# A change to a kernel

A Trainium2 kernel in raw Bass. Each change is traced through the code before it is run; then its result is given, and at the end why.

## The inputs

From the reference program:

~~~python
kernel_name = 'mk_gps_d2_gnn_r8_1b6e70'
~~~

The reference program's inputs, by name, type and shape:

~~~text
x: float32 [2500, 256]
src: int32 [42500]
dst: int32 [42500]
edge_type_8: int32 [42500]
L0_gnn_basis: float32 [4, 256, 256]
L0_gnn_comp: float32 [8, 4]
L0_gnn_loop_weight: float32 [256, 256]
L0_gnn_bias_param: float32 [256]
L0_mix_Wqkv: float32 [768, 256]
L0_mix_bqkv: float32 [768]
L0_mix_Wproj: float32 [256, 256]
L0_mix_bproj: float32 [256]
L0_mix_temperature: float32 [1, 8, 1, 1]
L0_ffn_gate_w: float32 [256, 8]
L0_ffn_gate_b: float32 [8]
L0_ffn_W1: float32 [8, 256, 512]
L0_ffn_b1: float32 [8, 512]
L0_ffn_W2: float32 [8, 512, 256]
L0_ffn_b2: float32 [8, 256]
L1_gnn_W: float32 [8, 256, 64]
L1_gnn_a: float32 [8, 128]
L1_gnn_Wo: float32 [512, 256]
L1_gnn_bo: float32 [256]
L1_mix_Wq: float32 [256, 256]
L1_mix_Wkv: float32 [512, 256]
L1_mix_Wproj: float32 [256, 256]
L1_mix_bproj: float32 [256]
L1_ffn_Wr: float32 [256, 8]
L1_ffn_br: float32 [8]
L1_ffn_W1: float32 [8, 256, 256]
L1_ffn_b1: float32 [8, 256]
L1_ffn_g1: float32 [8, 256]
L1_ffn_be1: float32 [8, 256]
L1_ffn_m1: float32 [8, 256]
L1_ffn_v1: float32 [8, 256]
L1_ffn_W2: float32 [8, 256, 256]
L1_ffn_b2: float32 [8, 256]
L1_ffn_g2: float32 [8, 256]
L1_ffn_be2: float32 [8, 256]
L1_ffn_m2: float32 [8, 256]
L1_ffn_v2: float32 [8, 256]
L1_ffn_Wo: float32 [8, 256, 256]
L1_ffn_bo: float32 [8, 256]
~~~

## The kernel

This version passes the check below. Parts that the changes do not touch are left out, as marked.

~~~python
from contextlib import ExitStack, contextmanager
import concourse.bass as bass
from concourse import mybir
F32 = mybir.dt.float32
F16 = mybir.dt.float16
I32 = mybir.dt.int32
ALU = mybir.AluOpType
ACT = mybir.ActivationFunctionType
AX = mybir.AxisListType.X
ds = bass.ds
P = 128
N = 2500
T = -(-N // P)
NP = T * P
LAST = N - (T - 1) * P
D = 256
K = D // P
E = 42500
EP, EC = 125, 340
assert EP * EC == E
R = 8
NB = 4
CB = EC // T
CW = CB + CB % 2
H = 8
DH = D // H
SUP = 2
UN = 6
NSUP = (E + T * (SUP * P - 1)) // (SUP * P)
NSUP = -(-NSUP // UN) * UN
NSLOT = NSUP * SUP
LN_EPS = 1e-5
# ... lines 33 to 35 left out
GT = 4
NG = T // GT
class Link:
    def __init__(self, eng, sem):
        self.eng, self.sem, self.base, self.k = eng, sem, 0, 0
    def inc(self, ins):
        ins.then_inc(self.sem, 1)
        self.k += 1
    def __call__(self, ins):
        self.inc(ins)
        self.eng.wait_ge(self.sem, self.base + self.k)
# ... lines 47 to 53 left out
        self.base, self.k = start + n * per, 0
def hold(eng, sem, value, held):
    eng.wait_ge(sem, value)
    eng.sem_inc(held, 1)
class Store:
    pass
def tensors(nc, ctx):
    def sb(name, shape, dt=F32):
        return ctx.enter_context(nc.sbuf_tensor(name, shape, dt))
    def ps(name, shape, dt=F32):
        return ctx.enter_context(nc.psum_tensor(name, shape, dt))
    sems = []
    def sem(name):
        sems.append(nc.alloc_semaphore(name))
        return sems[-1]
    @ctx.callback
    def _():
        nc.clear_and_free_semaphores(sems)
        nc.all_engine_barrier()
    return sb, ps, sem
def layernorm_stats(dve, link, st, stats, mean, var, taken=False):
    if not taken:
        with link.loop(T, 1) as t:
            link.inc(dve.bn_stats(stats[:, ds(t * 6, 6)], st.x[:, ds(t * D, D)]))
        dve.wait_ge(link.sem, link.base + link.k)
    s = stats[:, :].rearrange("p (t c) -> p t c", c=6)
    link.inc(dve.tensor_tensor(mean[:, :], s[:, :, 1], s[:, :, 4], ALU.add))
    link.inc(dve.tensor_tensor(s[:, :, 0], s[:, :, 1], s[:, :, 4], ALU.subtract))
    link(dve.tensor_tensor(var[:, :], s[:, :, 2], s[:, :, 5], ALU.add))
    link.inc(dve.tensor_scalar(mean[:, :], mean[:, :], 0.5, None, ALU.mult))
    link.inc(dve.tensor_scalar(var[:, :], var[:, :], 1.0 / D, LN_EPS, ALU.mult, ALU.add))
# ... lines 85 to 91 stand in the diff
        dst_i = sb("dst_i", [EP, EC], I32)
        src_i = sb("src_i", [EP, EC], I32)
# ... lines 94 to 114 stand in the diff
        rstd = sb("rstd", [P, T])
        xn = sb("xn", [P, 3, D])
        xT = sb("xT", [P, XR, D])
        loop_p = sb("loop_p", [P, 2, D])
        basis = sb("basis", [P, NB, K, D])
        comp = sb("comp", [P, R * NB])
# ... lines 121 to 135 stand in the diff
        rstd_ready = sem("rstd_ready")
        centered = sem("centered")
        xn_ready = sem("xn_ready")
# ... lines 139 to 141 left out
        lv_ready = sem("lv_ready")
        qk_ready = sem("qk_ready")
# ... lines 144 to 183 stand in the diff
                if XR <= t < 2 * XR:
                    sp.wait_ge(xT_stored[t - XR], 16)
                    sp.dma_start(st.xT_f[:, t - XR], st.xT_table[(t - XR) * P:(t - XR + 1) * P, :]).then_inc(st.xT_in[t - XR], 16)
            for r in range(XR):
                sp.wait_ge(xT_stored[r], 16 * (T // XR))
            sp.wait_ge(basis_in, 16 * (NB + 2))
# ... lines 190 to 242 stand in the diff
            link.inc(dve.tensor_scalar(src_i[:, :], e_i[:, :], 11, None, ALU.logical_shift_right))
# ... lines 244 to 300 stand in the diff
                    act.wait_ge(lv_ready, t - XR + 1)
                    act.wait_ge(qk_ready, t - XR + 1)
# ... lines 303 to 317 stand in the diff
            act.wait_ge(v1_made, 1)
            for t in range(T):
# ... lines 320 to 328 left out
                nc.scalar.copy(v1_t[:, :, t * (DH + 1):t * (DH + 1) + DH], p_lv[:, t % 2, D:].rearrange("p (h e) -> p h e", h=H))
                nc.scalar.copy(loop_p[:, t % 2], p_lv[:, t % 2, 0:D]).then_inc(lv_used, 1)
                act.wait_ge(qk_ready, t + 1)
# ... lines 332 to 338 stand in the diff
                    pe.wait_ge(xT_ready, t - 1)
# ... lines 340 to 354 stand in the diff
                for out, w, used, ready in ((p_lv, w_lv, lv_used, lv_ready), (p_qk, w_qk, qk_used, qk_ready)):
                    if t >= 2:
# ... lines 357 to 360 left out
def front0(nc, io, st):
    with ExitStack() as ctx:
        sb, ps, sem = tensors(nc, ctx)
# ... lines 364 to 377 left out
        dv = sem("dv1")
# ... lines 379 to 383 left out
        h_copied = sem("h_copied")
        h_stored = [sem(f"h_stored{u}") for u in range(2)]
# ... lines 386 to 391 stand in the diff
        @block.sync
        def _(sp):
            def load(t):
                sp.wait_ge(h_ready, 4 * (t - XR + 1))
                sp.dma_start(xT[:, t % XR], st.xT_table[t * P:(t + 1) * P, :]).then_inc(xT_in[t % XR], 16)
            for t in range(T):
                sp.wait_ge(h_copied, 4 * (t + 1))
                sp.dma_start(st.h_table[t * P:(t + 1) * P, :], h_out[:, t % 2]).then_inc(h_stored[t % 2], 16)
                if t + XR < T:
# ... lines 401 to 406 stand in the diff
            dve.memset(zero[:, :], 0.0).then_inc(zeroed, 1)
            def hots(g, u):
                if g >= 2:
                    dve.wait_ge(hot_used, g - 1)
                wide = [EP, P, CW]
# ... lines 412 to 418 left out
            def squares(t):
                part = qk_t[:, :, t * DH:(t + 1) * DH]
                link(dve.tensor_tensor(sq_t, part, part, ALU.mult))
                link(dve.tensor_reduce(st.nrm[:, :].rearrange("p (g t) -> p g t", g=2 * H)[:, :, t:t + 1], sq_t, AX, ALU.add))
            for t in range(T):
                hots(t, t % 2)
# ... lines 425 to 430 stand in the diff
            scale = float(DH) ** 0.25
# ... lines 432 to 453 left out
        def _(act):
            for t in range(T):
                if t >= 2:
                    act.wait_ge(h_stored[t % 2], 16 * (t // 2))
                for q in range(4):
                    act.wait_ge(h_ready, 4 * t + q + 1)
                    nc.scalar.copy(h_out[:, t % 2, q * 512:(q + 1) * 512], p_h[:, q]).then_inc(h_copied, 1)
            act.wait_ge(ss_ready, 1)
            nc.scalar.activation(st.nrm[:, :], st.nrm[:, :], ACT.Sqrt).then_inc(nrm_ready, 1)
# ... lines 463 to 497 left out
def mix0_and_gather(nc, io, st):
    RING = 6
    BF16 = mybir.dt.bfloat16
    with ExitStack() as ctx:
        sb, ps, sem = tensors(nc, ctx)
# ... lines 503 to 525 left out
        dv = sem("dv2")
        consts = sem("consts2")
# ... lines 528 to 552 left out
        block = ctx.enter_context(nc.Block())
# ... lines 554 to 566 left out
        def _(sp):
            sp.dma_start(st.w_p0[:, :, :], io["wproj0"].rearrange("(k p) o -> p k o", p=P)).then_inc(st.w_in0, 16)
            sp.dma_start(st.b_a0[:, :], io["L0_mix_bproj"].partition_broadcast(P)).then_inc(st.w_in0, 16)
            sp.dma_start(st.b_b0[:, :], io["L0_gnn_bias_param"].partition_broadcast(P)).then_inc(st.w_in0, 16)
            sp.dma_start(st.w_g0[:, :, :], io["L0_ffn_gate_w"].rearrange("(k p) o -> p k o", p=P)).then_inc(st.w_g0_in, 16)
            sp.dma_start(st.b_g0[:, :], io["L0_ffn_gate_b"].partition_broadcast(P)).then_inc(st.w_g0_in, 16)
        @block.gpsimd
        def _(pool):
            for s in range(NBATCH):
                r = s % RING
                if s >= RING:
                    pool.wait_ge(agg_done, GR * (s - RING + 1))
                for j in range(BATCH):
                    at = s * BATCH + j
                    pool.indirect_dma_start(rows[:, r, j], None, st.h_rows,
                                            bass.IndirectOffsetOnAxis(ap=st.row_rel[:, at:at + 1], axis=0)).then_inc(gathered[r], 16)
        @block.vector
        def _(dve):
# ... lines 585 to 599 left out
            for k in range(3):
                part = slice(k * DH, (k + 1) * DH)
                for c in range(2):
                    link.inc(dve.tensor_copy(turn_b[part, c * DH:(c + 1) * DH], st.ident[part, part]))
            dve.wait_ge(dv, link.base + link.k)
# ... lines 605 to 612 left out
            dve.sem_inc(consts, 1)
            def one_hot(s):
                dve.tensor_tensor(oh[:, s % RING], st.iota[:, :].unsqueeze(1).broadcast_to([P, BATCH, P]),
                                  st.dloc[:, s * BATCH:(s + 1) * BATCH].unsqueeze(2).broadcast_to([P, BATCH, P]),
                                  ALU.is_equal).then_inc(oh_ready, 1)
# ... lines 618 to 702 left out
            for p in range(PAIRS):
                keys(HG * p)
                if p:
                    s = kv_batch(p, SEAM)
                    tiles = tiles_of(s)
                    divide(BL * p - 1)
                    sums(s, tiles)
                for m in range(HG):
                    s = kv_batch(p, m)
                    tiles = None if s is None else tiles_of(s)
# ... lines 713 to 718 left out
                for g in range(BL):
                    q = BL * p + g
                    for c in range(CH):
                        s = y_batch(p, g, c)
                        tiles = None if s is None else tiles_of(s)
# ... lines 724 to 904 left out
def out0(nc, io, st):
    NO = 4
    with ExitStack() as ctx:
        sb, ps, sem = tensors(nc, ctx)
# ... lines 909 to 911 left out
        p_t = ps("p_t0", [P, 2, 512])
        p_o = ps("p_o0", [P, NO, 512])
        w_in = st.w_in0
        dv = sem("dv3")
# ... lines 916 to 920 left out
        block = ctx.enter_context(nc.Block())
# ... lines 922 to 984 left out
        sb, ps, sem = tensors(nc, ctx)
        mean = sb("mean_m", [P, T])
        sd = sb("sd_m", [P, T])
        rstd = sb("rstd_m", [P, T])
# ... lines 989 to 999 left out
        upper = sb("upper_m", [P, P])
        ones = sb("ones_m", [P, P])
# ... lines 1002 to 1007 left out
        count = sb("count_m", [P, NE])
        blocks_i = sb("blocks_i_m", [P, NE], I32)
        blocks = sb("blocks_m", [P, NE])
        cum = sb("cum_m", [P, NE])
        base = sb("base_m", [P, NE])
# ... lines 1013 to 1016 left out
        hi = sb("hi_m", [P, NCH])
        lo = sb("lo_m", [P, NCH])
# ... lines 1019 to 1023 left out
        after = sb("after_m", [1, NBM, NE])
        owner = sb("owner_m", [1, NBM])
        p_t = ps("p_t_m", [P, 2, 512])
# ... lines 1027 to 1030 left out
        w_in = st.w_g0_in
        dv = sem("dv_m")
        made = sem("made_m")
        consts = sem("consts_m")
        x_kept = sem("x_kept")
        xn_kept = sem("xn_kept")
        var_ready = sem("var_ready_m")
        sd_ready = sem("sd_ready_m")
        xn_ready = sem("xn_ready_m")
# ... lines 1040 to 1045 left out
        counted = sem("counted_m")
        hot_ready = sem("hot_ready_m")
        inverted = sem("inverted_m")
        block = ctx.enter_context(nc.Block())
        NCONST = 8
# ... lines 1051 to 1171 left out
        def _(act):
            act.wait_ge(var_ready, 1)
            nc.scalar.activation(sd[:, :], sd[:, :], ACT.Sqrt).then_inc(sd_ready, 1)
            for q in range(T // 2):
                act.wait_ge(transposed, q + 1)
                if q > 1:
                    act.wait_ge(gated, 2 * (q - 1))
                nc.scalar.copy(xT[:, q % 2], p_t[:, q % 2]).then_inc(xT_ready, 1)
            act.wait_ge(lg_ready, 1)
            nc.scalar.activation(lg[:, :, :], lg[:, :, :], ACT.Exp).then_inc(ex_ready, 1)
# ... lines 1182 to 1219 left out
        sb, ps, sem = tensors(nc, ctx)
# ... lines 1221 to 1228 left out
        p_t = ps("p_tg", [P, 2, 512])
# ... lines 1230 to 1241 left out
        block = ctx.enter_context(nc.Block())
# ... lines 1243 to 1262 left out
        def _(sp):
            sp.wait_ge(scattered, 16 * NBM)
            for g in range(NBLK):
                sp.dma_start(st.x[:, g * BT * D:(g + 1) * BT * D].rearrange("p (t d) -> p t d", d=D),
                             st.x_acc[g * BT * P:(g + 1) * BT * P, :].rearrange("(t p) d -> p t d", p=P)).then_inc(st.x_back[g], 16)
# ... lines 1268 to 1363 left out
        sb, ps, sem = tensors(nc, ctx)
        stats = sb("stats1", [P, T * 6])
        mean = sb("mean1", [P, T])
        sd = sb("sd1", [P, T])
        rstd = sb("rstd1", [P, T])
# ... lines 1369 to 1385 left out
        ones = sb("ones1", [2 * H, P])
# ... lines 1387 to 1391 left out
        p_t = ps("p_t1", [P, 2, 512])
# ... lines 1393 to 1395 left out
        p_c = ps("p_c1", [P, 2, 512])
        w_in = sem("w_in1")
        dv = sem("dv_front1")
        var_ready = sem("var_ready1")
        sd_ready = sem("sd_ready1")
        wa_ready = sem("wa_ready1")
        xn_ready = sem("xn_ready1")
# ... lines 1403 to 1419 left out
        spread = sem("spread1")
# ... lines 1421 to 1427 left out
        block = ctx.enter_context(nc.Block())
# ... lines 1429 to 1449 left out
        def _(pool):
            pool.memset(st.acc[:, :], 0.0).then_inc(acc_cleared, 1)
            pool.wait_ge(acc_cleared, 1)
# ... lines 1453 to 1464 left out
            def norm(t):
                if t >= 2:
                    dve.wait_ge(transposed, t - 1)
                dve.tensor_scalar(xn[:, t % 2], st.x[:, t * D:(t + 1) * D], mean[:, t:t + 1], rstd[:, t:t + 1],
                                  ALU.subtract, ALU.mult).then_inc(xn_ready, 1)
# ... lines 1470 to 1635 left out
        sb, ps, sem = tensors(nc, ctx)
# ... lines 1637 to 1648 left out
        dv = sem("dv_z")
        sum_ready = sem("sum_ready")
        ln_ready = sem("ln_ready")
        block = ctx.enter_context(nc.Block())
# ... lines 1653 to 1699 left out
        def _(act):
            wide = act.value_load(st.wide_flag[0:1, 0:1], min_val=0, max_val=1)
            with act.If(wide > 0):
                act.wait_ge(sum_ready, 1)
                nc.scalar.activation(zsum[:, :], zsum[:, :], ACT.Ln).then_inc(ln_ready, 1)
# ... lines 1705 to 1727 left out
        sb, ps, sem = tensors(nc, ctx)
# ... lines 1729 to 1741 left out
        dv = sem("dv_g")
# ... lines 1743 to 1756 left out
        block = ctx.enter_context(nc.Block())
        @block.gpsimd
        def _(pool):
            for s in range(NBATCH):
                r = s % RING
                if s >= RING:
                    pool.wait_ge(agg_done, GR * (s - RING + 1))
                for j in range(BATCH):
                    at = s * BATCH + j
                    pool.indirect_dma_start(rows[:, r, j], None, st.g_table,
                                            bass.IndirectOffsetOnAxis(ap=st.row_src[:, at:at + 1], axis=0)).then_inc(gathered[r], 16)
        @block.sync
        def _(sp):
            for s in range(NBATCH):
                if s >= NR:
                    sp.wait_ge(ohT_ready, s - NR + 1)
                if s == 8:
                    sp.dma_start(st.w_o1[:, :, :], io["L1_gnn_Wo"].rearrange("(k p) o -> p k o", p=P)).then_inc(st.w_in1, 16)
                    sp.dma_start(st.w_p1[:, :, :], io["wproj1"].rearrange("(k p) o -> p k o", p=P)).then_inc(st.w_in1, 16)
                    sp.dma_start(st.b_o1[:, :], io["L1_gnn_bo"].partition_broadcast(P)).then_inc(st.w_in1, 16)
                    sp.dma_start(st.b_p1[:, :], io["L1_mix_bproj"].partition_broadcast(P)).then_inc(st.w_in1, 16)
                sp.dma_start(where[:, s % NR], st.d_table[s * BATCH:(s + 1) * BATCH, :].partition_broadcast(P)).then_inc(where_in[s % NR], 16)
# ... lines 1779 to 1913 left out
def out1(nc, io, st):
    with ExitStack() as ctx:
        sb, ps, sem = tensors(nc, ctx)
# ... lines 1917 to 1925 left out
        p_t = ps("p_to", [P, 2, 512])
        p_m = ps("p_mo", [P, 2, 512])
        p_s = ps("p_so", [P, 2, 512])
        p_o = ps("p_oo", [P, 2, 512])
        w_in = st.w_in1
        dv = sem("dvo")
# ... lines 1932 to 1946 left out
        block = ctx.enter_context(nc.Block())
        @block.sync
        def _(sp):
            sp.dma_start(st.w_g[:, :, :], io["L1_ffn_Wr"].rearrange("(k p) o -> p k o", p=P)).then_inc(st.par_in, 16)
            sp.dma_start(st.b_g[:, :], io["L1_ffn_br"].partition_broadcast(P)).then_inc(st.par_in, 16)
            sp.dma_start(st.bo[:, :], io["L1_ffn_bo"]).then_inc(st.par_in, 16)
            for n in PARS:
                sp.dma_start(st.par[n][:, :], io["ffn_" + n]).then_inc(st.par_in, 16)
            for e in range(NE):
                for w, name in ((st.f1, "L1_ffn_W1"), (st.f2, "L1_ffn_W2"), (st.f3, "L1_ffn_Wo")):
                    sp.dma_start(w[:, e], io[name][e].rearrange("(k p) o -> p k o", p=P)).then_inc(st.ffn_w_in[e], 16)
# ... lines 1958 to 2101 left out
def ffn1(nc, io, st):
    with ExitStack() as ctx:
        sb, ps, sem = tensors(nc, ctx)
        par = st.par
        mean = sb("mean_f", [P, T])
        sd = sb("sd_f", [P, T])
        rstd = sb("rstd_f", [P, T])
# ... lines 2109 to 2118 left out
        dv = sem("dv_ffn")
        var_ready = sem("var_ready_f")
        sd_ready = sem("sd_ready_f")
# ... lines 2122 to 2124 left out
        xn_ready = sem("xn_ready_f")
# ... lines 2126 to 2143 left out
        block = ctx.enter_context(nc.Block())
# ... lines 2145 to 2157 left out
        def _(sp):
            for g in range(NBLK - 1):
                sp.wait_ge(y_used, (NE + 1) * (g + 1))
                sp.dma_start(io["out"][g * BT * P:(g + 1) * BT * P, :].rearrange("(t p) d -> p t d", p=P),
                             st.x[:, g * BT * D:(g + 1) * BT * D].rearrange("p (t d) -> p t d", d=D)).then_inc(x_out, 16)
            for j in range(BT):
                t = (NBLK - 1) * BT + j
                r = rows(STEPS - 1, j)
                sp.wait_ge(x_end, j + 1)
                sp.dma_start(io["out"][t * P:t * P + r, :], st.x[0:r, t * D:(t + 1) * D]).then_inc(x_out, 16)
            sp.wait_ge(x_out, 16 * (NBLK - 1 + BT))
        @block.vector
        def _(dve):
# ... lines 2171 to 2173 left out
            def norm(t):
                if t >= 2:
                    dve.wait_ge(turned, t - 1)
                dve.tensor_scalar(xn[:, t % 2], st.x[:, t * D:(t + 1) * D], mean[:, t:t + 1], rstd[:, t:t + 1],
                                  ALU.subtract, ALU.mult).then_inc(xn_ready, 1)
# ... lines 2179 to 2201 left out
            for n in "12":
# ... lines 2203 to 2208 left out
                dve.sem_inc(folded, 1)
# ... lines 2210 to 2250 left out
        def _(act):
            act.wait_ge(var_ready, 1)
            nc.scalar.activation(sd[:, :], sd[:, :], ACT.Sqrt).then_inc(sd_ready, 1)
            act.wait_ge(eps_added, 1)
            for n in "12":
                nc.scalar.activation(par["v" + n][:, :], par["v" + n][:, :], ACT.Sqrt).then_inc(roots, 1)
# ... lines 2257 to 2300 left out
        def _(pe):
            def turn(t):
                out = p_y[:, t // 2, 2 * (t % 2)] if t < BT else p_2[:, 0, 0:D]
                pe.wait_ge(xn_ready, t + 1)
# ... lines 2305 to 2399 left out
def program(nc, io):
    with ExitStack() as ctx:
        st = Store()
        def sb(name, shape, dt=F32):
            return ctx.enter_context(nc.sbuf_tensor(name, shape, dt))
        st.x = sb("x", [P, T * D])
        st.ident = sb("ident", [P, P])
        st.iota = sb("iota", [P, P])
        st.w_g0 = sb("w_g0", [P, K, 8])
        st.b_g0 = sb("b_g0", [P, 8])
        st.w_in0 = ctx.enter_context(nc.semaphore("w_in0"))
        st.w_g0_in = ctx.enter_context(nc.semaphore("w_g0_in"))
        st.rowmask = sb("rowmask", [P, 1])
        st.stats = sb("x_stats", [P, T * 6])
        st.row_rel = sb("row_rel", [P, NSLOT], I32)
        st.row_src = sb("row_src", [P, NSLOT + 2 * SUP], I32)
        st.dloc = sb("dloc", [P, NSLOT + 2 * SUP])
        st.tile_of = sb("tile_of", [1, NSUP + 2], I32)
        st.h_table = nc.dram_tensor("h_table", (NP, R * D), F32).ap()
        st.h_rows = st.h_table.rearrange("n (r d) -> (n r) d", r=R)
        with ExitStack() as layer0:
            st.qk = layer0.enter_context(nc.sbuf_tensor("qk", [P, 2 * H * T * DH], F32))[:, :]
            st.v1 = layer0.enter_context(nc.sbuf_tensor("v1", [P, H * T * (DH + 1)], F32))[:, :]
            st.nrm = layer0.enter_context(nc.sbuf_tensor("nrm", [P, 2 * H * T], F32))
            with ExitStack() as edges:
                st.slot_hi = edges.enter_context(nc.sbuf_tensor("slot_hi", [EP, EC], F32))
                st.slot_lo = edges.enter_context(nc.sbuf_tensor("slot_lo", [EP, T, CW], F16))
                st.rec_hi = edges.enter_context(nc.sbuf_tensor("rec_hi", [EP, T, CW], F16))
                st.rec_lo = edges.enter_context(nc.sbuf_tensor("rec_lo", [EP, T, CW], F16))
                st.iota_s = edges.enter_context(nc.sbuf_tensor("iota_s", [P, NSLOT], F16))
# ... lines 2430 to 2435 stand in the diff
                slots_and_dense(nc, io, st)
                front0(nc, io, st)
            st.w_p0 = layer0.enter_context(nc.sbuf_tensor("w_p0", [P, K, D], F32))
            st.b_a0 = layer0.enter_context(nc.sbuf_tensor("b_a0", [P, D], F32))
# ... lines 2440 to 2442 left out
        st.moe_w_in = ctx.enter_context(nc.semaphore("moe_w_in"))
        st.x_back = [ctx.enter_context(nc.semaphore(f"x_back{g}")) for g in range(NBLK)]
        st.xn_table = nc.dram_tensor("xn_table", (NP, D), F32).ap()
        st.x_acc = nc.dram_tensor("x_acc", (NP + P, D), F32).ap()
# ... lines 2447 to 2457 left out
        st.g_table = nc.dram_tensor("g_table", (NP, ROW1), F32).ap()
        st.d_table = nc.dram_tensor("d_table", (NSLOT, P), mybir.dt.bfloat16).ap()
        st.z_table = nc.dram_tensor("z_table", (NP, H), F32).ap()
        with ExitStack() as gat:
# ... lines 2462 to 2474 left out
            st.w_in1 = gat.enter_context(nc.semaphore("w_in_o1"))
# ... lines 2476 to 2478 left out
            def gat_sb(name, shape):
                return gat.enter_context(nc.sbuf_tensor(name, shape, F32))
            st.ffn_w_in = [gat.enter_context(nc.semaphore(f"ffn_w_in{e}")) for e in range(NE)]
            st.par_in = gat.enter_context(nc.semaphore("par_in"))
# ... lines 2483 to 2508 left out
    io, fed = {}, {}
# ... lines 2510 to 2512 left out
        io[name] = nc.dram_tensor(f"in_{name}", a.shape, _mybir.dt.from_np(a.dtype), kind="ExternalInput").ap()
# ... lines 2514 to 2517 left out
~~~

## The check

Each version is built for the chip and then run in the instruction-level simulator with its race detector on. The run must end, and the outputs must be finite and agree with the reference within bounds. A version can fail by a data race, a semaphore race, a deadlock, NaN or inf, wrong values, a read of memory that it has not written, or a refusal by the build. The simulator fills memory that was never written with NaN and refuses most reads of bytes that still belong to an earlier tile. The race detector takes semaphore waits and drains, with what follows from them, as order. Queue order serves between TensorE's matmuls and transposes, except in the row-tile case below; on another engine it does not order a compute instruction's write after an earlier compute instruction's read, whatever the distance. It also counts as data races, when nothing orders them, two engines on one PSUM bank and 32-partition quadrant, reads included; two matmuls from different row tiles of one tiling mode into one bank and quadrant; and two Pool instructions in which different Q7 cores both read or both write the same 16 partitions, the cores being counted from each operand's start partition. A wait on an engine's compute instruction covers its earlier compute instructions. Most reads of SBUF or PSUM bytes last written under another tensor's name are refused, padding included.

## Change 1, to the kernel above

~~~diff
--- before.py
+++ after.py
@@ -85,7 +85,11 @@
     link(dve.scalar_tensor_tensor(out=s[:, :, 3], in0=s[:, :, 0], scalar=0.25, in1=s[:, :, 0], op0=ALU.mult, op1=ALU.mult))
     link(dve.tensor_tensor(var[:, :], var[:, :], s[:, :, 3], ALU.add))
 XR = 4
-PREFIX_AT = 1
+MARK = 49152.0
+SPREAD = 32 + T
+CQ = T - 1
+PREFIX_AT = 3
+TILES_AT = 5
 def slots_and_dense(nc, io, st):
     with ExitStack() as ctx:
         sb, ps, sem = tensors(nc, ctx)
@@ -94,21 +98,23 @@
         et_i = sb("et_i", [EP, EC], I32)
         e_a = sb("e_a", [EP, EC])
         e_i = sb("e_i", [EP, EC], I32)
-        e_tile = sb("e_tile", [EP, EC])
+        e_tile = sb("e_tile", [EP, EC], F16)
         hot = sb("hot", [EP, T, EC], F16)
-        ones_e = sb("ones_e", [EP, EC], F16)
-        scan = sb("scan", [EP, T, EC])
-        iota_t = sb("iota_t", [P, T])
-        upper = sb("upper", [P, P])
-        ones = sb("ones", [P, P])
-        tcount = sb("tcount", [EP, T])
-        need = sb("need", [P, T])
-        need_i = sb("need_i", [P, T], I32)
-        cum = sb("cum", [P, T])
-        ones_t = sb("ones_t", [P, T])
-        base = sb("base", [P, T])
-        tos = sb("tos", [1, NSUP])
-        sup_i = sb("sup_i", [1, NSUP])
+        pos = sb("pos", [EP, EC])
+        col_at = sb("col_at", [EP, CQ + SPREAD], F16)
+        before = sb("before", [P, P], F16)
+        tiles_before = sb("tiles_before", [P, SPREAD])
+        ones_e = sb("ones_e", [SPREAD, EC], F16)
+        spread = sb("spread", [SPREAD, T, EP], F16)
+        scan = sb("scan", [SPREAD, EC])
+        tcount = sb("tcount", [SPREAD, 1])
+        need = sb("need", [SPREAD, 1])
+        need_i = sb("need_i", [SPREAD, 1], I32)
+        cum = sb("cum", [SPREAD, 1])
+        base = sb("base", [SPREAD, 1])
+        start_i = sb("start_i", [SPREAD, EC], I32)
+        start_h = sb("start_h", [SPREAD, EC], F16)
+        begun = sb("begun", [T, NSUP], F16)
         stats = sb("stats", [P, T * 6])
         mean = sb("mean", [P, T])
         sd = sb("sd", [P, T])
@@ -121,15 +127,15 @@
         w_lv = sb("w_lv", [P, K, 2 * D])
         w_qk = sb("w_qk", [P, K, 2 * D])
         b_qk = sb("b_qk", [P, 2 * D])
-        b_v = sb("b_v", [P, D])
-        cmp_s = scan[0:1, :, :].rearrange("p t c -> p (t c)")[:, 0:NSUP * T].rearrange("p (s t) -> p s t", t=T)
-        p_t = ps("p_c", [P, 2, D])
+        p_c = ps("p_c", [P, 512])
+        p_s = ps("p_s", [P, 512])
         p_x = ps("p_x", [P, 2, 512])
         p_lv = ps("p_lv", [P, 2, 512])
         p_qk = ps("p_qk", [P, 2, 512])
         x_cleared = sem("x_cleared")
         x_in = [sem(f"x_in{g}") for g in range(NG)]
         w_in = sem("w_in")
+        b_in = sem("b_in")
         basis_in = sem("basis_in")
         var_ready = sem("var_ready")
         sd_ready = sem("sd_ready")
@@ -144,40 +150,53 @@
         lv_used = sem("lv_used")
         qk_used = sem("qk_used")
         loop_added = sem("loop_added")
+        qk_added = sem("qk_added")
+        dst_in = sem("dst_in")
         edges_in = sem("edges_in")
         made = sem("made")
         consts = sem("consts")
+        spread_made = sem("spread_made")
         v1_made = sem("v1_made")
-        v_added = sem("v_added")
         dv = sem("dv")
+        tile_hot_ready = sem("tile_hot_ready")
         counted = sem("counted")
+        need_ready = sem("need_ready")
         prefixed = sem("prefixed")
+        begun_ready = sem("begun_ready")
+        tiles_found = sem("tiles_found")
+        tiles_taken = sem("tiles_taken")
+        start_ready = sem("start_ready")
+        slots_put = sem("slots_put")
+        slots_taken = sem("slots_taken")
         block = ctx.enter_context(nc.Block())
-        NCONST = 16
+        NCONST = 13
         qk_t = st.qk.rearrange("p (g n) -> p g n", g=2 * H)
         v1_t = st.v1.rearrange("p (h n) -> p h n", h=H)
         @block.sync
         def _(sp):
-            sp.dma_start(dst_i[:, :], io["dst"].rearrange("(p c) -> p c", p=EP)).then_inc(edges_in, 16)
+            def load_x(g):
+                sp.dma_start(st.x[:, g * GT * D:(g + 1) * GT * D].rearrange("p (t d) -> p t d", d=D),
+                             io["x"][g * GT * P:(g + 1) * GT * P, :].rearrange("(t p) d -> p t d", p=P)).then_inc(x_in[g], 16)
+            load_x(0)
+            sp.dma_start(dst_i[:, :], io["dst"].rearrange("(p c) -> p c", p=EP)).then_inc(dst_in, 16)
+            sp.dma_start(w_lv[:, :, 0:D], io["L0_gnn_loop_weight"].rearrange("(k p) o -> p k o", p=P)).then_inc(w_in, 16)
+            sp.dma_start(w_lv[:, :, D:], io["wqkv0"][:, 2 * D:].rearrange("(k p) o -> p k o", p=P)).then_inc(w_in, 16)
+            sp.dma_start(w_qk[:, :, :], io["wqkv0"][:, 0:2 * D].rearrange("(k p) o -> p k o", p=P)).then_inc(w_in, 16)
             sp.dma_start(src_i[:, :], io["src"].rearrange("(p c) -> p c", p=EP)).then_inc(edges_in, 16)
             sp.dma_start(et_i[:, :], io["edge_type_8"].rearrange("(p c) -> p c", p=EP)).then_inc(edges_in, 16)
-            for g in range(NG - 1):
-                sp.dma_start(st.x[:, g * GT * D:(g + 1) * GT * D].rearrange("p (t d) -> p t d", d=D),
-                             io["x"][g * GT * P:(g + 1) * GT * P, :].rearrange("(t p) d -> p t d", p=P)).then_inc(x_in[g], 16)
+            for g in range(1, NG - 1):
+                load_x(g)
             first = (NG - 1) * GT
             sp.dma_start(st.x[:, first * D:(T - 1) * D].rearrange("p (t d) -> p t d", d=D),
                          io["x"][first * P:(T - 1) * P, :].rearrange("(t p) d -> p t d", p=P)).then_inc(x_in[NG - 1], 16)
             sp.wait_ge(x_cleared, 1)
             sp.dma_start(st.x[0:LAST, (T - 1) * D:T * D], io["x"][(T - 1) * P:N, :]).then_inc(x_in[NG - 1], 16)
-            sp.dma_start(w_lv[:, :, 0:D], io["L0_gnn_loop_weight"].rearrange("(k p) o -> p k o", p=P)).then_inc(w_in, 16)
-            sp.dma_start(w_lv[:, :, D:], io["wqkv0"][:, 2 * D:].rearrange("(k p) o -> p k o", p=P)).then_inc(w_in, 16)
-            sp.dma_start(w_qk[:, :, :], io["wqkv0"][:, 0:2 * D].rearrange("(k p) o -> p k o", p=P)).then_inc(w_in, 16)
-            sp.dma_start(b_qk[:, :], io["L0_mix_bqkv"][0:2 * D].partition_broadcast(P)).then_inc(w_in, 16)
-            sp.dma_start(b_v[:, :], io["L0_mix_bqkv"][2 * D:].partition_broadcast(P)).then_inc(w_in, 16)
+            sp.dma_start(b_qk[:, :], io["L0_mix_bqkv"][0:2 * D].partition_broadcast(P)).then_inc(b_in, 16)
             for b in range(NB):
                 sp.dma_start(basis[:, b], io["L0_gnn_basis"][b].rearrange("(k p) o -> p k o", p=P)).then_inc(basis_in, 16)
             sp.dma_start(comp[:, :], io["L0_gnn_comp"].rearrange("r b -> (r b)").partition_broadcast(P)).then_inc(basis_in, 16)
             sp.dma_start(st.temp[:, :], io["temp0"].partition_broadcast(P)).then_inc(basis_in, 16)
+            sp.dma_start(st.b_v[:, :], io["L0_mix_bqkv"][2 * D:].partition_broadcast(P)).then_inc(st.b_v_in, 16)
             for t in range(T):
                 sp.wait_ge(xT_ready, t + 1)
                 sp.dma_start(st.xT_table[t * P:(t + 1) * P, :], xT[:, t % XR]).then_inc(xT_stored[t % XR], 16)
@@ -190,53 +209,86 @@
         @block.gpsimd
         def _(pool):
             pool.memset(st.x[:, (T - 1) * D:T * D], 0.0).then_inc(x_cleared, 1)
-            pool.iota(iota_t[:, :], pattern=[[1, T]], base=0, channel_multiplier=0, allow_small_or_imprecise_dtypes=True).then_inc(consts, 1)
+            pool.memset(st.ident[:, :], 0.0).then_inc(made, 1)
+            pool.memset(before[:, :], 1.0).then_inc(made, 1)
+            pool.memset(tiles_before[:, :], 1.0).then_inc(made, 1)
+            pool.memset(st.rowmask[:, :], 1.0).then_inc(made, 1)
+            pool.memset(spread[:, :, :], 0.0).then_inc(made, 1)
+            pool.memset(col_at[:, :], 0.0).then_inc(made, 1)
+            pool.wait_ge(made, 6)
+            pool.affine_select(out=st.ident[:, :], in_=st.ident[:, :], compare_op=ALU.not_equal, fill=1.0,
+                               base=0, pattern=[[-1, P]], channel_multiplier=1).then_inc(consts, 1)
+            pool.memset(v1_t.rearrange("p h (t e) -> p h t e", t=T)[:, :, :, DH:DH + 1], 1.0).then_inc(v1_made, 1)
+            pool.memset(col_at[:, CQ:CQ + 1], 1.0).then_inc(consts, 1)
+            pool.memset(col_at[:, CQ + 32:CQ + 33], 1.0).then_inc(consts, 1)
+            pool.affine_select(out=before[:, :], in_=before[:, :], compare_op=ALU.is_gt, fill=0.0,
+                               base=0, pattern=[[1, P]], channel_multiplier=-1).then_inc(made, 1)
+            pool.affine_select(out=tiles_before[:, 0:32], in_=tiles_before[:, 0:32], compare_op=ALU.is_gt, fill=0.0,
+                               base=0, pattern=[[1, 32]], channel_multiplier=-1).then_inc(consts, 1)
+            pool.affine_select(out=tiles_before[:, 32:], in_=tiles_before[:, 32:], compare_op=ALU.is_gt, fill=0.0,
+                               base=0, pattern=[[1, SPREAD - 32]], channel_multiplier=-1).then_inc(consts, 1)
+            pool.wait_ge(made, 7)
+            pool.affine_select(out=before[:, :], in_=before[:, :], compare_op=ALU.not_equal, fill=MARK,
+                               base=0, pattern=[[-1, P]], channel_multiplier=1).then_inc(consts, 1)
             pool.iota(st.iota_s[:, :], pattern=[[1, NSLOT]], base=0, channel_multiplier=0, allow_small_or_imprecise_dtypes=True).then_inc(consts, 1)
+            pool.memset(ones_e[:, :], 1.0).then_inc(consts, 1)
+            pool.affine_select(out=spread[:, :, :], in_=spread[:, :, :], compare_op=ALU.not_equal, fill=1.0,
+                               base=0, pattern=[[-1, T], [0, EP]], channel_multiplier=1).then_inc(made, 1)
+            pool.wait_ge(made, 8)
+            pool.affine_select(out=spread[:, :, :], in_=spread[:, :, :], compare_op=ALU.not_equal, fill=float(SUP * P),
+                               base=-32, pattern=[[-1, T], [0, EP]], channel_multiplier=1).then_inc(spread_made, 1)
+            pool.affine_select(out=st.rowmask[:, :], in_=st.rowmask[:, :], compare_op=ALU.is_gt, fill=0.0,
+                               base=LAST, pattern=[[0, 1]], channel_multiplier=-1).then_inc(consts, 1)
             pool.iota(st.iota[:, :], pattern=[[1, P]], base=0, channel_multiplier=0, allow_small_or_imprecise_dtypes=True).then_inc(consts, 1)
-            pool.iota(sup_i[:, :], pattern=[[1, NSUP]], base=0, channel_multiplier=0, allow_small_or_imprecise_dtypes=True).then_inc(consts, 1)
             pool.memset(st.dloc[:, NSLOT:], -1.0).then_inc(consts, 1)
             pool.memset(st.row_src[:, NSLOT:], 0).then_inc(consts, 1)
             pool.memset(st.tile_of[:, NSUP:], 0).then_inc(consts, 1)
-            pool.memset(st.slot_lo[:, :, CB:], 0.0).then_inc(consts, 1)
-            pool.memset(st.rec_hi[:, :, CB:], 0.0).then_inc(consts, 1)
-            pool.memset(st.rec_lo[:, :, CB:], 0.0).then_inc(consts, 1)
-            pool.memset(ones[:, :], 1.0).then_inc(consts, 1)
-            pool.memset(ones_e[:, :], 1.0).then_inc(consts, 1)
-            pool.memset(ones_t[:, :], 1.0).then_inc(consts, 1)
-            pool.memset(st.ident[:, :], 0.0).then_inc(made, 1)
-            pool.memset(upper[:, :], 1.0).then_inc(made, 1)
-            pool.memset(st.rowmask[:, :], 1.0).then_inc(made, 1)
-            pool.wait_ge(made, 3)
-            pool.affine_select(out=st.ident[:, :], in_=st.ident[:, :], compare_op=ALU.not_equal, fill=1.0,
-                               base=0, pattern=[[-1, P]], channel_multiplier=1).then_inc(consts, 1)
-            pool.affine_select(out=upper[:, :], in_=upper[:, :], compare_op=ALU.is_gt, fill=0.0,
-                               base=0, pattern=[[1, P]], channel_multiplier=-1).then_inc(consts, 1)
-            pool.affine_select(out=st.rowmask[:, :], in_=st.rowmask[:, :], compare_op=ALU.is_gt, fill=0.0,
-                               base=LAST, pattern=[[0, 1]], channel_multiplier=-1).then_inc(consts, 1)
-            pool.memset(st.v1[:, :], 1.0).then_inc(v1_made, 1)
+            pool.memset(st.slot_lo[:, :, CB:], 0.0)
+            pool.memset(st.rec_hi[:, :, CB:], 0.0)
+            pool.memset(st.rec_lo[:, :, CB:], 0.0)
             pool.iota(st.iota_h[:, :, :], pattern=[[1, P], [0, CW]], base=0, channel_multiplier=0, allow_small_or_imprecise_dtypes=True)
-            def add_lv(t):
+            pool.wait_ge(b_in, 16)
+            for t in range(T):
                 pool.wait_ge(lv_used, t + 1)
-                pool.wait_ge(xn_ready, t + 1)
                 x = st.x[:, t * D:(t + 1) * D]
                 pool.tensor_tensor(x, x, loop_p[:, t % 2], ALU.add).then_inc(loop_added, 1)
-                v = v1_t[:, :, t * (DH + 1):t * (DH + 1) + DH]
-                pool.tensor_tensor(v, v, b_v[:, :].rearrange("p (h e) -> p h e", h=H), ALU.add).then_inc(v_added, 1)
-            def add_qk(t):
                 pool.wait_ge(qk_used, t + 1)
                 part = qk_t[:, :, t * DH:(t + 1) * DH]
-                pool.tensor_tensor(part, part, b_qk[:, :].rearrange("p (g e) -> p g e", g=2 * H), ALU.add).then_inc(v_added, 1)
-            pool.wait_ge(w_in, 80)
-            for t in range(T):
-                add_lv(t)
-                add_qk(t)
+                pool.tensor_tensor(part, part, b_qk[:, :].rearrange("p (g e) -> p g e", g=2 * H), ALU.add).then_inc(qk_added, 1)
         @block.vector
         def _(dve):
             link = Link(dve, dv)
-            dve.wait_ge(edges_in, 48)
-            link.inc(dve.tensor_scalar(e_i[:, :], dst_i[:, :], 7, None, ALU.logical_shift_right))
-            link(dve.tensor_scalar(dst_i[:, :], dst_i[:, :], P - 1, None, ALU.bitwise_and))
-            link.inc(dve.tensor_copy(e_tile[:, :], e_i[:, :]))
+            def norm(lo, hi):
+                s = stats[:, lo * 6:hi * 6].rearrange("p (t c) -> p t c", c=6)
+                m, v = mean[:, lo:hi], sd[:, lo:hi]
+                for t in range(lo, hi):
+                    if t % GT == 0:
+                        dve.wait_ge(x_in[t // GT], 16 if t // GT < NG - 1 else 32)
+                    link.inc(dve.bn_stats(stats[:, t * 6:(t + 1) * 6], st.x[:, t * D:(t + 1) * D]))
+                dve.wait_ge(dv, link.base + link.k)
+                link.inc(dve.tensor_tensor(m, s[:, :, 1], s[:, :, 4], ALU.add))
+                link.inc(dve.tensor_tensor(s[:, :, 0], s[:, :, 1], s[:, :, 4], ALU.subtract))
+                link(dve.tensor_tensor(v, s[:, :, 2], s[:, :, 5], ALU.add))
+                link.inc(dve.tensor_scalar(m, m, -0.5, None, ALU.mult))
+                link.inc(dve.tensor_scalar(v, v, 1.0 / D, LN_EPS, ALU.mult, ALU.add))
+                link(dve.scalar_tensor_tensor(out=s[:, :, 3], in0=s[:, :, 0], scalar=0.25, in1=s[:, :, 0], op0=ALU.mult, op1=ALU.mult))
+                link(dve.tensor_tensor(v, v, s[:, :, 3], ALU.add))
+                dve.sem_inc(var_ready, 1)
+            def scaled(lo, hi, n):
+                dve.wait_ge(sd_ready, n)
+                link(dve.reciprocal(rstd[:, lo:hi], sd[:, lo:hi]))
+                dve.sem_inc(rstd_ready, 1)
+            norm(0, GT)
+            dve.wait_ge(dst_in, 16)
+            link(dve.tensor_scalar(e_i[:, :], dst_i[:, :], 7, None, ALU.logical_shift_right))
+            scaled(0, GT, 1)
+            link.inc(dve.tensor_scalar(dst_i[:, :], dst_i[:, :], P - 1, None, ALU.bitwise_and))
+            link(dve.tensor_copy(e_tile[:, :], e_i[:, :]))
+            for t in range(T):
+                last = dve.tensor_scalar(hot[:, t], e_tile[:, :], float(t), None, ALU.is_equal)
+                if t % GT == GT - 1:
+                    last.then_inc(tile_hot_ready, 1)
+            dve.wait_ge(edges_in, 32)
             link(dve.tensor_scalar(e_a[:, :], src_i[:, :], float(R * P), 1.0, ALU.mult, ALU.add))
             link(dve.scalar_tensor_tensor(out=e_a[:, :], in0=et_i[:, :], scalar=float(P), in1=e_a[:, :], op0=ALU.mult, op1=ALU.add))
             link(dve.tensor_tensor(e_i[:, :], e_a[:, :], dst_i[:, :], ALU.add))
@@ -244,57 +296,63 @@
             link(dve.tensor_scalar(et_i[:, :], e_i[:, :], 2047, None, ALU.bitwise_and))
             link.inc(dve.tensor_copy(st.rec_hi[:, :, 0:CB], src_i[:, :].rearrange("p (t c) -> p t c", t=T)))
             link.inc(dve.tensor_copy(st.rec_lo[:, :, 0:CB], et_i[:, :].rearrange("p (t c) -> p t c", t=T)))
-            for g in range(NG):
-                dve.wait_ge(x_in[g], 16 if g < NG - 1 else 32)
-                for t in range(g * GT, (g + 1) * GT):
-                    link.inc(dve.bn_stats(stats[:, t * 6:(t + 1) * 6], st.x[:, t * D:(t + 1) * D]))
-            dve.wait_ge(dv, link.base + link.k)
-            layernorm_stats(dve, link, st, stats, mean, sd, taken=True)
-            dve.sem_inc(var_ready, 1)
-            link(dve.tensor_scalar(mean[:, :], mean[:, :], -1.0, None, ALU.mult))
-            dve.wait_ge(sd_ready, 1)
-            link(dve.reciprocal(rstd[:, :], sd[:, :]))
-            dve.sem_inc(rstd_ready, 1)
+            norm(GT, T)
+            scaled(GT, T, 2)
             dve.wait_ge(consts, NCONST)
-            link(dve.tensor_tensor(hot[:, :, :], e_tile[:, :].unsqueeze(1).broadcast_to([EP, T, EC]),
-                                   iota_t[0:EP, :].unsqueeze(2).broadcast_to([EP, T, EC]), ALU.is_equal))
-            link(dve.tensor_reduce(tcount[:, :], hot[:, :, :], AX, ALU.add))
-            dve.sem_inc(counted, 1)
-            dve.wait_ge(basis_in, 16 * (NB + 2))
-            for r in range(R):
-                out = st.w_rel[:, :, r * D:(r + 1) * D]
-                for b in range(NB):
-                    c = comp[:, r * NB + b:r * NB + b + 1]
-                    if b == 0:
-                        link(dve.tensor_scalar(out, basis[:, b], c, None, ALU.mult))
-                    else:
-                        link(dve.scalar_tensor_tensor(out=out, in0=basis[:, b], scalar=c, in1=out, op0=ALU.mult, op1=ALU.add))
-            dve.wait_ge(prefixed, 1)
-            link(dve.tensor_scalar(need_i[:, :], p_t[:, 0, 0:T], float(SUP * P - 1), None, ALU.add))
+            count = p_c[0:SPREAD, 0:EC]
+            dve.wait_ge(counted, 1)
+            link(dve.tensor_reduce(tcount[:, :], count, AX, ALU.add))
+            link(dve.tensor_scalar(need_i[:, :], tcount[:, :], float(SUP * P - 1), None, ALU.add))
             link(dve.tensor_scalar(need_i[:, :], need_i[:, :], 8, None, ALU.logical_shift_right))
             link(dve.tensor_copy(need[:, :], need_i[:, :]))
-            link(dve.tensor_tensor_scan(cum[:, :], ones_t[:, :], need[:, :], 0.0, ALU.mult, ALU.add))
-            link(dve.tensor_tensor(cum[:, :], cum[:, :], need[:, :], ALU.subtract))
-            link(dve.tensor_scalar(base[:, :], cum[:, :], float(SUP * P), -1.0, ALU.mult, ALU.add))
-            link(dve.tensor_tensor(base[0:EP, :], base[0:EP, :], p_t[0:EP, 1, 0:T], ALU.add))
-            link(dve.tensor_tensor(cmp_s, cum[0:1, :].unsqueeze(1).broadcast_to([1, NSUP, T]),
-                                   sup_i[:, :].unsqueeze(2).broadcast_to([1, NSUP, T]), ALU.is_le))
-            link(dve.tensor_reduce(tos[:, :], cmp_s, AX, ALU.add))
-            link(dve.tensor_scalar(st.tile_of[:, 0:NSUP], tos[:, :], -1.0, None, ALU.add))
+            dve.sem_inc(need_ready, 1)
+            link.inc(dve.tensor_tensor_scan(scan[:, :], ones_e[:, :], count, 0.0, ALU.mult, ALU.add))
+            dve.wait_ge(prefixed, 1)
+            link.inc(dve.tensor_copy(cum[:, :], p_s[0:SPREAD, 0:1]))
+            link(dve.tensor_scalar(base[:, :], p_s[0:SPREAD, 0:1], float(SUP * P), None, ALU.mult))
+            link.inc(dve.scalar_tensor_tensor(out=start_i[:, :], in0=scan[:, :], scalar=base[:, 0:1], in1=count, op0=ALU.add, op1=ALU.subtract))
+            link(dve.tensor_scalar(begun[:, :], st.iota_s[0:T, 0:NSUP], cum[0:T, 0:1], None, ALU.is_ge))
+            dve.sem_inc(begun_ready, 1)
+            link.inc(dve.tensor_scalar(start_i[0:32, :], start_i[0:32, :], SUP * P - 1, None, ALU.bitwise_and))
+            link(dve.tensor_scalar(start_i[32:, :], start_i[32:, :], 8, None, ALU.logical_shift_right))
+            link(dve.tensor_copy(start_h[:, :], start_i[:, :]))
+            dve.sem_inc(start_ready, 1)
+            def relation(n):
+                r, b = n // NB, n % NB
+                out = st.w_rel[:, :, r * D:(r + 1) * D]
+                c = comp[:, r * NB + b:r * NB + b + 1]
+                if b == 0:
+                    link(dve.tensor_scalar(out, basis[:, b], c, None, ALU.mult))
+                else:
+                    link(dve.scalar_tensor_tensor(out=out, in0=basis[:, b], scalar=c, in1=out, op0=ALU.mult, op1=ALU.add))
+            dve.wait_ge(tiles_found, 1)
+            dve.tensor_scalar(st.tile_of[:, 0:NSUP], p_c[0:1, 0:NSUP], -1.0, None, ALU.add).then_inc(tiles_taken, 1)
+            dve.wait_ge(basis_in, 16 * (NB + 2))
+            done = 0
             for t in range(T):
-                link.inc(dve.tensor_tensor_scan(scan[:, t], ones_e[:, :], hot[:, t], base[0:EP, t:t + 1], ALU.mult, ALU.add))
-            dve.wait_ge(dv, link.base + link.k)
-            link(dve.tensor_tensor(scan[:, :, :], scan[:, :, :], hot[:, :, :], ALU.mult))
-            link(dve.tensor_reduce(e_a[:, :], scan[:, :, :].rearrange("p t c -> p c t"), AX, ALU.add))
-            link(dve.tensor_copy(dst_i[:, :], e_a[:, :]))
+                dve.wait_ge(slots_put, t + 1)
+                if t == 0:
+                    link.inc(dve.tensor_copy(pos[:, :], p_s[0:EP, 0:EC]))
+                else:
+                    link.inc(dve.tensor_tensor(pos[:, :], pos[:, :], (p_s, p_c)[t % 2][0:EP, 0:EC], ALU.max))
+                dve.wait_ge(dv, link.base + link.k)
+                dve.sem_inc(slots_taken, 1)
+                if t % 2:
+                    for n in range(done, done + 3):
+                        relation(n)
+                    done += 3
+            link(dve.tensor_scalar(dst_i[:, :], pos[:, :], -MARK, None, ALU.add))
             link.inc(dve.tensor_scalar(src_i[:, :], dst_i[:, :], 7, None, ALU.logical_shift_right))
             link(dve.tensor_scalar(et_i[:, :], dst_i[:, :], P - 1, None, ALU.bitwise_and))
             link.inc(dve.tensor_copy(st.slot_hi[:, :], src_i[:, :]))
             link(dve.tensor_copy(st.slot_lo[:, :, 0:CB], et_i[:, :].rearrange("p (t c) -> p t c", t=T)))
+            for n in range(done, R * NB):
+                relation(n)
         @block.scalar
         def _(act):
-            act.wait_ge(var_ready, 1)
-            nc.scalar.activation(sd[:, :], sd[:, :], ACT.Sqrt).then_inc(sd_ready, 1)
+            def deviation(lo, hi, n):
+                act.wait_ge(var_ready, n)
+                nc.scalar.activation(sd[:, lo:hi], sd[:, lo:hi], ACT.Sqrt).then_inc(sd_ready, 1)
             def turned(t):
                 act.wait_ge(transposed, t + 1)
                 if t >= XR:
@@ -303,15 +361,19 @@
                     act.wait_ge(xT_stored[t % XR], 16 * (t // XR))
                 nc.scalar.copy(xT[:, t % XR], p_x[:, t % 2, 0:D]).then_inc(xT_ready, 1)
             def center(t):
+                if t == GT:
+                    deviation(GT, T, 2)
+                    act.wait_ge(rstd_ready, 2)
                 if t >= 3:
                     act.wait_ge(transposed, t - 2)
                 nc.scalar.activation(xn[:, t % 3], st.x[:, t * D:(t + 1) * D], ACT.Identity, bias=mean[:, t:t + 1]).then_inc(centered, 1)
             def scaled(t):
                 act.wait_ge(centered, t + 1)
                 nc.scalar.activation(xn[:, t % 3], xn[:, t % 3], ACT.Copy, scale=rstd[:, t:t + 1]).then_inc(xn_ready, 1)
-            act.wait_ge(rstd_ready, 1)
+            deviation(0, GT, 1)
             center(0)
             center(1)
+            act.wait_ge(rstd_ready, 1)
             scaled(0)
             scaled(1)
             turned(0)
@@ -332,7 +394,7 @@
                 nc.scalar.copy(qk_t[:, :, t * DH:(t + 1) * DH], p_qk[:, t % 2].rearrange("p (g e) -> p g e", g=2 * H)).then_inc(qk_used, 1)
         @block.tensor
         def _(pe):
-            pe.wait_ge(consts, NCONST)
+            pe.wait_ge(consts, 1)
             def turn(t):
                 pe.wait_ge(xn_ready, t + 1)
                 if t >= 2:
@@ -340,15 +402,41 @@
                 for k in range(K):
                     last = pe.transpose(p_x[:, t % 2, k * P:(k + 1) * P], xn[:, t % 3, k * P:(k + 1) * P], st.ident[:, :])
                 last.then_inc(transposed, 1)
+            def count():
+                pe.wait_ge(consts, NCONST)
+                for t in range(T):
+                    if t % GT == 0:
+                        pe.wait_ge(tile_hot_ready, t // GT + 1)
+                    last = pe.matmul(p_c[0:SPREAD, 0:EC], col_at[:, CQ - t:CQ - t + SPREAD], hot[:, t], start=t == 0, stop=t == T - 1)
+                last.then_inc(counted, 1)
             def prefix():
-                pe.wait_ge(counted, 1)
-                pe.matmul(p_t[:, 0, 0:T], ones[0:EP, :], tcount[:, :], start=True, stop=True)
-                pe.matmul(p_t[0:EP, 1, 0:T], upper[0:EP, 0:EP], tcount[:, :], start=True, stop=True).then_inc(prefixed, 1)
+                pe.wait_ge(need_ready, 1)
+                pe.matmul(p_s[0:SPREAD, 0:1], tiles_before[0:T, :], need[0:T, :], start=True, stop=True).then_inc(prefixed, 1)
+            def tiles():
+                pe.wait_ge(begun_ready, 1)
+                pe.wait_ge(start_ready, 1)
+                pe.matmul(p_c[0:1, 0:NSUP], ones_e[0:T, 0:1], begun[:, :], start=True, stop=True).then_inc(tiles_found, 1)
+            def put(t):
+                if t >= 2:
+                    pe.wait_ge(slots_taken, t - 1)
+                elif t:
+                    pe.wait_ge(tiles_taken, 1)
+                out = (p_s, p_c)[t % 2][0:EP, 0:EC]
+                pe.matmul(out, before[0:EP, 0:EP], hot[:, t], start=True, stop=False)
+                pe.matmul(out, spread[:, t], start_h[:, :], start=False, stop=True).then_inc(slots_put, 1)
             turn(0)
-            pe.wait_ge(w_in, 80)
+            pe.wait_ge(w_in, 48)
             for t in range(T):
+                if t == 1:
+                    count()
                 if t == PREFIX_AT:
                     prefix()
+                if t == TILES_AT:
+                    tiles()
+                    pe.wait_ge(spread_made, 1)
+                if TILES_AT <= t < TILES_AT + T // 2:
+                    put(2 * (t - TILES_AT))
+                    put(2 * (t - TILES_AT) + 1)
                 if t + 1 < T:
                     turn(t + 1)
                 pe.wait_ge(xT_ready, t + 1)
@@ -386,6 +474,7 @@
         hot_ready = sem("hot_ready")
         hot_used = sem("hot_used")
         rec_ready = sem("rec_ready")
+        v_added = sem("v_added")
         block = ctx.enter_context(nc.Block())
         qk_t = st.qk.rearrange("p (g n) -> p g n", g=2 * H)
         v1_t = st.v1.rearrange("p (h n) -> p h n", h=H)
@@ -401,6 +490,12 @@
                     load(t + XR)
             for u in range(2):
                 sp.wait_ge(h_stored[u], 16 * (T // 2))
+        @block.gpsimd
+        def _(pool):
+            pool.wait_ge(st.b_v_in, 16)
+            for t in range(T):
+                v = v1_t[:, :, t * (DH + 1):t * (DH + 1) + DH]
+                pool.tensor_tensor(v, v, st.b_v[:, :].rearrange("p (h e) -> p h e", h=H), ALU.add).then_inc(v_added, 1)
         @block.vector
         def _(dve):
             link = Link(dve, dv)
@@ -425,6 +520,7 @@
                 if t:
                     squares(t - 1)
             squares(T - 1)
+            dve.wait_ge(v_added, T)
             tail = v1_t[:, :, (T - 1) * (DH + 1):T * (DH + 1)]
             link(dve.tensor_scalar(tail, tail, st.rowmask[:, 0:1], None, ALU.mult))
             dve.sem_inc(ss_ready, 1)
@@ -2430,6 +2526,8 @@
                 st.iota_h = edges.enter_context(nc.sbuf_tensor("iota_h", [EP, P, CW], F16))
                 st.w_rel = edges.enter_context(nc.sbuf_tensor("w_rel", [P, K, R * D], F32))
                 st.temp = edges.enter_context(nc.sbuf_tensor("temp", [P, H], F32))
+                st.b_v = edges.enter_context(nc.sbuf_tensor("b_v", [P, D], F32))
+                st.b_v_in = ctx.enter_context(nc.semaphore("b_v_in"))
                 st.xT_table = nc.dram_tensor("xT_table", (NP, D), F32).ap()
                 st.xT_f = edges.enter_context(nc.sbuf_tensor("xT_f", [P, XR, D], F32))
                 st.xT_in = [ctx.enter_context(nc.semaphore(f"xT_in{r}")) for r in range(XR)]
~~~

### Trace

1. The hunks, in order.
- Constants: `SPREAD` = 52, `CQ` = 19, `PREFIX_AT` = 3, `TILES_AT` = 5; T = 20, NG = 5, CB = 17, NSUP = 186.
- SBUF: new `pos`, `col_at` [125, 71], `before`, `tiles_before`, `spread` [52, 20, 125], `start_i`, `start_h`, `begun`; `scan` shrinks from [125, 20, 340] to [52, 340].
- PSUM: `p_t` gives way to `p_c` and `p_s`; `b_v` leaves the phase; `b_in` and new semaphores; `NCONST` = 13.
- Sync: loads reordered, `dst_in` split off, `w_in` holds three loads.
- Pool: constants rebuilt, `v1` memset narrowed, `xn_ready` wait and v add removed.
- Vector: layer norm in two parts, `hot` per tile, counts and slots taken from PSUM.
- Scalar: `deviation` in two parts, `rstd_ready` waits moved.
- Tensor: `count`, `prefix`, `tiles`, `put`.
- `front0`: a Pool block adds `st.b_v`; Vector waits for `v_added`.
- `program`: `st.b_v`, `st.b_v_in`.

2. Space and operands. PSUM banks: 1 + 1 + 2 + 2 + 2 = 8, the limit. SBUF falls: `scan` alone drops from 27200 to 1360 bytes a partition, `spread` adds 5000. `start_i[32:, :]` starts at partition 32 with 20 partitions. The scan and the `start_i` instruction each take one PSUM tensor input, `count`. Matmul pairs are F16 with F16, or F32 with F32 in `prefix`. No printed operand breaks a stated rule.

3. Counts. `consts` increments: ident 1, `col_at` 2, `tiles_before` 2, `before` 1, `iota_s` 1, `ones_e` 1, rowmask 1, iota 1, three memsets 3: 13, equal to `NCONST`. The first is the ident select, which `pe.wait_ge(consts, 1)` needs. `made` reaches 6, 7, 8 at its waits. `w_in` is 3 × 16 = 48, `edges_in` 32, `tile_hot_ready` 5. All agree.

4. Pool neighbours. `col_at[:, 19:20]` and `col_at[:, 51:52]`, and the two `tiles_before` halves, are disjoint columns with start partition 0, written after `wait_ge(made, 6)`. The second selects on `before` and `spread` sit behind `made` 7 and 8. The padding memsets of `slot_lo`, `rec_hi`, `rec_lo` lose their increments; they write column 17, Vector writes columns 0 to 16, and the readers are in the next phase, behind `nc.all_engine_barrier()`.

5. Removed wait `pool.wait_ge(xn_ready, t + 1)`. Can Pool write `st.x` tile t while `center(t)` reads it? `lv_used` t+1 comes from a Scalar copy of `p_lv`, which needs `xT_ready` t+1, `transposed` t+1, `xn_ready` t+1, `centered` t+1. The wait on `lv_ready` in the Scalar loop is among the lines left out. `bn_stats` of tile t precedes `var_ready`, which `center(t)` follows. The printed chain covers both readers.

6. Vector front. `link.inc(dve.tensor_scalar(dst_i, dst_i, P - 1 ...))` follows a `link(...)` on the read of `dst_i`. The `hot` writes follow the linked `e_tile` copy. The rewrite of `e_i` follows that same link. `center(0)` reads `mean` after `deviation(0, GT, 1)` waited `var_ready` 1; `center(4)` after `var_ready` 2 and `rstd_ready` 2. The sign moves into `-0.5`, matching the old `0.5` then `-1.0`.

7. Deadlock at t == GT? Vector reaches `scaled(GT, T, 2)` and waits `sd_ready` 2, given in `center(4)`. That needs Scalar progress on tiles up to about 2, which needs Tensor work at loop t ≤ 2. `count()` at t = 1 needs `consts` 13 (before Pool's loop) and `tile_hot_ready` (before `norm(GT, T)`). `prefix()` at t = 3 blocks Tensor until `need_ready`; by then `turn(0..3)` and the matmuls of tiles 0 to 2 are issued. The order of the Scalar loop is left out; the passing order ran `center` ahead of `turn`, and `turn(3)` precedes the block. With `center(0)`, `center(1)` and `turned(0)` up front, `center(4)` falls at loop t ≤ 2. The printed waits, `transposed` 2, are met. No cycle shows.

8. Bank `p_c`. Tensor writes in `count`; Vector reads after `counted`: reduce, scan, `start_i`. `tiles()` writes after `begun_ready` and `start_ready`, both incremented after a link wait. Vector reads after `tiles_found`; `put(1)` waits `tiles_taken` 1. `put(t)` for t ≥ 2 waits `slots_taken` t−1, given after the read of slot t−2 completed: t = 2 needs 1, t = 19 needs 18.

9. Bank `p_s`. `prefix` writes, Vector reads `cum` and `base` after `prefixed`; `put(0)` follows `tiles()` on the Tensor queue, whose waits cover those reads. In `put`, the two matmuls have K = 125 and K = 52, both from partition 0, so the same row start. `tiles()` and `put` use different banks or a wait.

10. Vector read-after-write. `link.inc(scan)` and `link.inc(cum)` are covered by `link(base)`. `link.inc(start_i)` is covered by `link(begun)`. The two halves of `start_i` are disjoint. In the `pos` loop each trip ends with `wait_ge(dv, ...)`. The `tile_of` instruction has no link but shares nothing with its neighbours. `relation` runs 3 per odd t, ten times: `done` = 30, and 30, 31 follow; 32 in all.

11. Values. `col_at[:, 19 - t : 71 - t]` has ones at local columns t and t + 32, so rows t and t + 32 of `p_c` hold per-column counts of tile t; other rows are written as 0. `tiles_before[k, j]` = 1 for j > k in each half gives exclusive prefix sums in both row groups. `start_i` = inclusive scan + 256·cum − count, an exclusive start. Low part < 256, high part ≤ 186, both exact in F16. `spread[k, t]` is 1 at k = t and 256 at k − 32 = t, so the second matmul restores the start.

12. `before[k, m]` is 1 for m > k and `MARK` on the diagonal; 49152 = 1.5·2^15 is exact in F16. `put(t)` gives rank within the column + start + `MARK`·hot. An unmarked entry is at most 186·256 + 125 = 47741 < 49152, so the max picks the edge's own tile, and `-MARK` leaves a zero-based slot, as the old `base` − 1 plus inclusive scan did. `begun` sums tiles with s ≥ cum; `iota_s` is exact to 186. `tile_of` agrees with the old formula.

13. `v1`. The narrowed memset writes column 32 of each tile; Scalar writes columns 0 to 31 after `v1_made`. All bytes get written. In `front0` Pool adds to disjoint column ranges from partition 0, after `b_v_in` 16. Vector's `tail` multiply waits `v_added` 20. Any other readers of `v1` in `front0` would be among the lines left out. The `b_v` load into new `st.b_v` is not waited in its own phase, and nothing there reads it; its semaphore lives in the outer context.

14. Weighing. No printed line gives a fault. The riskiest new access is `put(1)` overwriting `p_c` against Vector's read for `tile_of`, closed by `pe.wait_ge(tiles_taken, 1)`. Residual risk lies in the unseen Scalar loop order and in builder checks on the integer and F16 operands. The version is expected to pass.

Verdict before the run: it passes the check (chance of passing: 66 in 100).

### Result

The version passed the check. It also gave the right result on a Trainium2 chip.

## Why change 1 passed

A near version failed with a data race:

~~~text
PsumBankConflict: PSUM bank conflict (core 0): DVE READ(p_c) and the earlier PE WRITE(p_c) both use PSUM bank 0, partitions 0-31, and nothing orders them: the earlier instruction is PE instruction #41 and engine DVE is only synchronized with PE instructions through #34.
Prior Instruction I-880 :  PE Matmult wait:S[need_ready]>=1 out=[dt.float32@p_c_set+340:[[512, 52], [1, 1]]] in=[dt.float32@need_set:[[1, 20], [1, 1]], dt.float32@tiles_before_set:[[52, 20], [1, 52]]] start_tensor_calc=True stop_tensor_calc=True tile_size=(32, 64) tile_position=(0, 0)  update:S[prefixed]++1
[cut]
~~~

From that version to this one:

~~~diff
--- before.py
+++ after.py
@@ -309,6 +309,6 @@
             link.inc(dve.tensor_tensor_scan(scan[:, :], ones_e[:, :], count, 0.0, ALU.mult, ALU.add))
             dve.wait_ge(prefixed, 1)
-            link.inc(dve.tensor_copy(cum[:, :], p_c[0:SPREAD, EC:EC + 1]))
-            link(dve.tensor_scalar(base[:, :], p_c[0:SPREAD, EC:EC + 1], float(SUP * P), None, ALU.mult))
+            link.inc(dve.tensor_copy(cum[:, :], p_s[0:SPREAD, 0:1]))
+            link(dve.tensor_scalar(base[:, :], p_s[0:SPREAD, 0:1], float(SUP * P), None, ALU.mult))
             link.inc(dve.scalar_tensor_tensor(out=start_i[:, :], in0=scan[:, :], scalar=base[:, 0:1], in1=count, op0=ALU.add, op1=ALU.subtract))
             link(dve.tensor_scalar(begun[:, :], st.iota_s[0:T, 0:NSUP], cum[0:T, 0:1], None, ALU.is_ge))
@@ -412,5 +412,5 @@
             def prefix():
                 pe.wait_ge(need_ready, 1)
-                pe.matmul(p_c[0:SPREAD, EC:EC + 1], tiles_before[0:T, :], need[0:T, :], start=True, stop=True).then_inc(prefixed, 1)
+                pe.matmul(p_s[0:SPREAD, 0:1], tiles_before[0:T, :], need[0:T, :], start=True, stop=True).then_inc(prefixed, 1)
             def tiles():
                 pe.wait_ge(begun_ready, 1)
~~~

The phase uses all eight PSUM banks (1 + 1 + 2 + 2 + 2), and `p_c` and `p_s` are shared between Tensor writes and Vector reads. The tightest place is `prefix()`. Vector gives `dve.sem_inc(need_ready, 1)` and at once issues `tensor_tensor_scan(scan[:, :], ones_e[:, :], count, ...)`, which reads `p_c`, before `dve.wait_ge(prefixed, 1)`. The prefix matmul waits only for `need_ready`, so the scan and the matmul are unordered.

The rule comes from the Trainium skill, "PSUM — Partial Sum Buffer": two engines on one bank and 32-partition quadrant collide even on disjoint columns. The message applies the same rule.

The near version wrote the prefix to `p_c[0:SPREAD, EC:EC + 1]`, column 340, beside `count` in columns 0 to 339. The message names that matmul, I-880, `wait:S[need_ready]>=1`, `p_c_set+340`, against a DVE read of `p_c` in bank 0, partitions 0-31. The read is cut off, but the code leaves one candidate: the reduce of `count` completes before `need_ready`, and later reads follow the `prefixed` wait, so it is the scan, the one `p_c` read between the two.

This version writes `p_s[0:SPREAD, 0:1]`, another bank, and Vector first reads `p_s` after `dve.wait_ge(prefixed, 1)`. The scan then overlaps no Tensor access to `p_c` until `tiles()`, which waits for `begun_ready` and `start_ready`.

The trace in hindsight. The forecast was right. Steps 8 and 9 decided it by listing accesses to `p_c` and `p_s`, though neither noted that the scan runs unordered with `prefix()`, and step 14 named `put(1)` as riskiest instead.

Step 12's bound "at most 186·256 + 125 = 47741" is true but loose: the needed 256-slot groups number at most (42500 + 20·255) // 256 = 185, so 185·256 + 125 = 47485 also bounds an unmarked entry; both are below 49152.

Steps 5, 7 and 13 rested on left-out lines: the Scalar loop order and any other `v1` readers in `front0`. The simulator pass settles those and the operand doubts for the check; the chip run gave the right result.

To carry over. When a change packs a new matmul output into PSUM, list every Vector or Scalar access to that bank between the semaphore that releases the matmul and the wait for its completion; disjoint columns of one bank and quadrant do not separate two engines.
